# Re-ordering of Pool mask set-up, PSUM bank assignment and cross-engine waits in the sparse spiking MoE kernel

A Trainium2 kernel in raw Bass, reviewed for correctness before it was run.

## The reference

~~~python
import numpy as np
import jax
import jax.numpy as jnp
def _softmax(x, axis=-1):
    return jax.nn.softmax(x, axis=axis)
def _gelu(x):
    return jax.nn.gelu(x, approximate=True)
def _silu(x):
    return jax.nn.silu(x)
def _sigmoid(x):
    return jax.nn.sigmoid(x)
def _layernorm(x, axis=-1, eps=1e-05):
    m = jnp.mean(x, axis=axis, keepdims=True)
    v = jnp.var(x, axis=axis, keepdims=True)
    return (x - m) / jnp.sqrt(v + eps)
def _scatter_add(tgt, idx, src, axis=0):
    return tgt.at[idx].add(src)
def _segment_sum(src, seg, n):
    return jax.ops.segment_sum(src, seg, n)
kernel_name = 'mk_adaln_ffn_d1_seqx_r4_637a3e'
def setup_inputs(seed: int=0):
    np.random.seed(seed)
    _w = jnp.asarray
    def _rec_inputs():
        import jax
        import jax.numpy as jnp
        _rk = jax.random.key(seed)
        x = -0.000125 + 0.9999 * jax.random.normal(jax.random.fold_in(_rk, 1), (32, 64, 256), jnp.float32)
        _lenS = 64 - jax.random.randint(jax.random.fold_in(_rk, 7), (32,), 0, max(1, 64 // 4) + 1, jnp.int32)
        _lenS2 = 64 - jax.random.randint(jax.random.fold_in(_rk, 8), (32,), 0, max(1, 64 // 4) + 1, jnp.int32)
        cond_1024 = jax.random.uniform(jax.random.fold_in(_rk, 11), (32, 256), jnp.float32, 0.0, 0.999927)
        return (x, cond_1024)
    x, cond_1024 = _rec_inputs()
    def _L0_cond_setup():
        import jax, jax.numpy as jnp
        import numpy as np
        DT = 0.001
        key = jax.random.key(seed)
        k1, k2 = jax.random.split(key)
        inputs = jax.random.normal(k1, (16, 512, 256), dtype=jnp.float32)
        initial_state = jax.random.uniform(k2, (16, 256), dtype=jnp.float32)
        return {'inputs': inputs, 'initial_state': initial_state}
    _L0_cond_all = _L0_cond_setup()
    _L0_cond_in = {k: v for k, v in _L0_cond_all.items() if k in ()}
    del _L0_cond_all
    def _L0_ffn_setup():
        import jax, jax.numpy as jnp
        import numpy as np
        HID, FFN, E, K = (256, 1024, 8, 2)
        CAP_FACTOR = 1.25
        key = jax.random.key(seed)
        k1, k2, k3, k4 = jax.random.split(key, 4)
        B, T = (4, 512)
        x = jax.random.normal(k1, (B, T, HID), dtype=jnp.float32)
        router_w = jax.random.normal(k2, (E, HID), dtype=jnp.float32) * 0.02
        w1 = jax.random.normal(k3, (E, HID, FFN), dtype=jnp.float32) * 0.02
        w2 = jax.random.normal(k4, (E, FFN, HID), dtype=jnp.float32) * 0.02
        return {'x': x, 'router_w': router_w, 'w1': w1, 'w2': w2}
    _L0_ffn_all = _L0_ffn_setup()
    _L0_ffn_in = {k: v for k, v in _L0_ffn_all.items() if k in ('router_w', 'w1', 'w2')}
    del _L0_ffn_all
    return {'x': x, 'cond_1024': cond_1024, 'L0_ffn_router_w': _L0_ffn_in['router_w'], 'L0_ffn_w1': _L0_ffn_in['w1'], 'L0_ffn_w2': _L0_ffn_in['w2']}
def reference(x, cond_1024, L0_ffn_router_w, L0_ffn_w1, L0_ffn_w2):
    import jax
    import jax.numpy as jnp
    def _L0_cond_ref(inputs, initial_state):
        import jax, jax.numpy as jnp
        import numpy as np
        DT = 0.001
        rates = jax.nn.relu(inputs) * DT
        c = initial_state[:, None, :] + jnp.cumsum(rates, axis=1)
        fl = jnp.floor(c)
        prev = jnp.concatenate([jnp.floor(initial_state)[:, None, :], fl[:, :-1, :]], axis=1)
        spikes = fl - prev
        return spikes / DT
    def _L0_ffn_ref(x, router_w, w1, w2):
        import jax, jax.numpy as jnp
        import numpy as np
        HID, FFN, E, K = (256, 1024, 8, 2)
        CAP_FACTOR = 1.25
        B, T, H = x.shape
        N = B * T
        x_flat = x.reshape(N, H)
        C = max(1, int(CAP_FACTOR * N / E * K))
        logits = x_flat @ router_w.T
        probs = jax.nn.softmax(logits, axis=-1)
        top_v, top_i = jax.lax.top_k(probs, K)
        top_v = top_v / jnp.sum(top_v, axis=-1, keepdims=True)
        out = jnp.zeros_like(x_flat)
        for k in range(K):
            eid = top_i[:, k]
            gate = top_v[:, k]
            onehot = jax.nn.one_hot(eid, E, dtype=jnp.int32)
            pos = jnp.take_along_axis(jnp.cumsum(onehot, axis=0), eid[:, None], axis=1)[:, 0] - 1
            keep = pos < C
            slot = jnp.where(keep, eid * C + pos, E * C)
            buf = jnp.zeros((E * C + 1, H), dtype=x.dtype).at[slot].add(x_flat * keep[:, None].astype(x.dtype))
            expert_in = buf[:E * C].reshape(E, C, H)
            h = jax.nn.gelu(jnp.einsum('ech,ehf->ecf', expert_in, w1), approximate=False)
            y = jnp.einsum('ecf,efh->ech', h, w2)
            tok = y.reshape(E * C, H)[jnp.minimum(slot, E * C - 1)]
            out = out + tok * (gate * keep.astype(x.dtype))[:, None]
        return out.reshape(B, T, H)
    x = x + _L0_ffn_ref(_L0_cond_ref(x, cond_1024), L0_ffn_router_w, L0_ffn_w1, L0_ffn_w2)
    return x
_drawn_inputs = setup_inputs
def setup_inputs(seed=0):
    import zlib
    import numpy as np
    out = dict(_drawn_inputs(seed))
    spreads = {}
    factors = {}
    for name, (base, spread) in spreads.items():
        noise = np.random.default_rng([zlib.crc32(name.encode()), seed]).standard_normal(out[name].shape)
        drawn = base * np.exp(spread * noise) if base else spread * noise
        out[name] = jnp.asarray(drawn.astype(out[name].dtype))
    for name, factor in factors.items():
        out[name] = (out[name] * factor).astype(out[name].dtype)
    return out
~~~

## The kernel before

This version failed with a data race:

~~~text
RaceCondition: Serialization hazard (Pool instruction with Q7 core 2 writing SBUF partitions 32-47 then Pool instruction with Q7 core 0 writing SBUF partitions 32-47): the earlier instruction is Pool instruction #9 and engine Pool is only synchronized with Pool instructions through #5 when the current instruction issues; two Q7 cores both reading, or both writing, the same 16 SBUF partitions at the same time can corrupt data and hang the Pool engine (seen on trn2 hardware). Make the Pool engine wait for the earlier instruction's completion before it issues the current one.
Earlier instruction:
I-130 :  PL Memset out=[dt.float32@ident_set:[[128, 128], [1, 128]]] mode=Const constant=0  update:S[consts]++1
Current instruction:
I-135 :  PL TensorScalarAffineSelect out=[dt.bfloat16@ident3_set+1024:[[32, 32], [1, 32]]] in=[R[Pool_val_1065353216_136], dt.bfloat16@ident3_set+1024:[[32, 32], [1, 32]]] base=0 pattern=[[-1, 32]] channel_multiplier=1 compare_op=AluOpType.not_equal fill_value=nan  update:S[masks]++1
~~~

Parts that the change does not touch are left out, as marked.

~~~python
from contextlib import ExitStack
import concourse.bass as bass
import numpy as np
from concourse import mybir
F32 = mybir.dt.float32
BF16 = mybir.dt.bfloat16
I32 = mybir.dt.int32
U32 = mybir.dt.uint32
ALU = mybir.AluOpType
ACT = mybir.ActivationFunctionType
AX_X = mybir.AxisListType.X
P = 128
DT = np.float32(0.001)
SPIKE = float(np.float32(1.0) / DT)
TOP_K = 2
CAP_FACTOR = 1.25
HALF_ULP = 2.0 ** -25
RUN_MAX = 0.49
FAR = 4096.0
def adaln_ffn_kernel(nc, x, cond, router_w, w1, w2, out):
    B, T, H = x.shape
    E, _, FFN = w1.shape
    N = B * T
    TILES = N // P
    BPT = P // T
    KC = H // P
    FC = FFN // P
    CAP = max(1, int(CAP_FACTOR * N / E * TOP_K))
    ST = 2
    SLOTS = ST * P
    PAIRS = 80
    EVENTS = P
    JM = 8
    IDLE_TILES = -(-(SLOTS + PAIRS) // P)
    GROUPS = [(0, 1), (1, 3), (4, 4)]
    XG = TILES // 2
    GW = 2 * H
# ... lines 38 to 41 left out
    with ExitStack() as ctx:
        def sb(name, shape, dt=F32):
            return ctx.enter_context(nc.sbuf_tensor(name, shape, dt))
        def psum(name, shape, dt=F32):
            return ctx.enter_context(nc.psum_tensor(name, shape, dt))
        def sem(name):
            return ctx.enter_context(nc.semaphore(name))
# ... lines 49 to 75 left out
        RING = 4
        rate = sb("rate", [P, RING, 2, H])
        theta_tok = sb("theta_tok", [P, TILES, H])
        XW = H + 4
# ... lines 80 to 108 left out
        unused = sb("unused", [P, ST])
        base = sb("base", [P, ST, TOP_K * E])
        rank_s = sb("rank_s", [P, ST, TOP_K * E])
        kept = sb("kept", [P, ST, TOP_K * E])
        routed = sb("routed", [P, ST, 2 * E], BF16)
        pair_at = sb("pair_at", [P, ST, E])
        ev_end = sb("ev_end", [P, ST, E])
        ev_start = sb("ev_start", [P, ST, E])
        ev_start_b = sb("ev_start_b", [P, ST, E], BF16)
        top_sum = sb("top_sum", [P, ST])
        top_inv = sb("top_inv", [P, ST])
        gate1 = sb("gate1", [P, ST])
        gate2 = sb("gate2", [P, ST])
        gates_a = sb("gates_a", [P, ST, E])
        gates_b = sb("gates_b", [P, ST, E])
        gates = sb("gates", [P, ST, E])
        gates_r = sb("gates_r", [P, ST, E])
        pair_info = sb("pair_info", [P, ST, 6, E], BF16)
        to_pair = sb("to_pair", [P, ST, E, PAIRS], BF16)
        from_start = sb("from_start", [P, ST, E, EVENTS], BF16)
        from_end = sb("from_end", [P, ST, E, EVENTS], BF16)
        ev_pair = sb("ev_pair", [P, E, PAIRS])
        nth = sb("nth", [P, E])
        nth_hit = sb("nth_hit", [P, E, JM])
        nth_chan = sb("nth_chan", [P, E, JM])
        ev_chan = sb("ev_chan", [P, E])
        ev_far = sb("ev_far", [P, E])
        ev_row = sb("ev_row", [P, E])
# ... lines 137 to 150 left out
        NV = 8 + 1 + ST + 1 + 2 * ST * E
# ... lines 152 to 178 left out
        GQ = 4
        NQ = TILES // GQ
        V = 28
# ... lines 182 to 262 left out
        y_mm = sem("y_mm")
        y_add = sem("y_add")
        out_done = sem("out_done")
        CUM = [bank[i] for i in range(3)]
        DIF = [bank[3 + i] for i in range(3)]
        count_ps = bank[6][:, 0:TILES]
        within_ps = bank[6][:, 32:32 + TILES]
        total_ps_s = bank[6][:, 64:64 + TILES]
        slotsT_ps = [bank[k][:, 0:SLOTS] for k in range(KC)]
        slots_ps = [bank[2 + t][:, 0:H + 3] for t in range(ST)]
        logit_s = bank[4][:, 0:ST * E].rearrange("p (t e) -> p t e", t=ST)
        rank_ps_s = bank[5][:, 0:ST * 2 * E].rearrange("p (t e) -> p t e", t=ST)
        place_ps = bank[5][:, 64:64 + ST * 2 * E].rearrange("p (t e) -> p t e", t=ST)
        idle_ps = bank[7][0:PAIRS, 0:2]
        pair_ps = bank[7][0:PAIRS, 32:32 + 6 * E].rearrange("p (e i) -> p e i", e=E)
        verdict_ps = bank[7][0:1, 128:129]
        MAP = [bank[i % 2] for i in range(len(GROUPS))]
        HID = [[bank[2], bank[3]], [bank[4], bank[5]]]
        CH = FC // 2
        def map_ps(g):
            e0, ne = GROUPS[g]
            return (MAP[g][:, 0:ne * PAIRS].rearrange("p (e n) -> p e n", e=ne),
                    MAP[g][:, 400:400 + ne * (JM + 1)].rearrange("p (e n) -> p e n", e=ne))
        bias_set = sem("bias_set")
        warmed = sem("warmed")
        csum = bank[0][:, 0:KC * P].rearrange("p (k n) -> p k n", k=KC)
        logit = bank[1][:, 0:E]
        rank_ps = bank[2][:, 0:TOP_K * E]
        total_ps = bank[3][:, 0:TOP_K * E]
        block = ctx.enter_context(nc.Block())
        @block.sync
        def _(sp):
            quarter = TILES // 4
            for i in range(4):
                sp.dma_start(x_sb[:, i * quarter:(i + 1) * quarter, :],
                             x_tiles[:, i * quarter:(i + 1) * quarter, :]).then_inc(x_in[i], 16)
            for e in range(E):
                sp.dma_start(w2_sb[:, e, :, :], w2[e].rearrange("(f p) c -> p f c", p=P)).then_inc(w2_in[e], 16)
                if e == 1:
                    for i in range(4):
# ... lines 303 to 305 left out
            sp.wait_ge(added, 16 * E)
            sp.wait_ge(verdict_set, 1)
            with sp.If(sp.value_load(verdict[0:1, 0:1]) != P * NV):
                with sp.Fori(0, TILES) as j:
# ... lines 310 to 321 left out
        def _(pool):
            g = nc.gpsimd
            g.memset(ident3[:, :], 0.0).then_inc(consts, 1)
            g.memset(cum_seq[:, :], 1.0).then_inc(consts, 1)
            g.memset(step_seq[:, :], 0.0).then_inc(consts, 1)
            g.memset(cum_tile[:, :], 1.0).then_inc(consts, 1)
            g.memset(ident[:, :], 0.0).then_inc(consts, 1)
            pool.wait_ge(consts, 1)
            for i in range(3):
                g.affine_select(out=ident3[i * B:(i + 1) * B, :], in_=ident3[i * B:(i + 1) * B, :],
                                compare_op=ALU.not_equal, fill=1.0, base=0, pattern=[[-1, B]],
                                channel_multiplier=1).then_inc(masks, 1)
            pool.wait_ge(consts, 5)
            for m in (cum_seq, cum_tile):
                g.affine_select(out=m[:, :], in_=m[:, :], compare_op=ALU.is_ge, fill=0.0, base=0,
                                pattern=[[1, P]], channel_multiplier=-1).then_inc(consts, 1)
            g.affine_select(out=step_seq[:, :], in_=step_seq[:, :], compare_op=ALU.not_equal, fill=1.0, base=0,
                            pattern=[[-1, P]], channel_multiplier=1).then_inc(consts, 1)
            pool.wait_ge(consts, 8)
            g.memset(cum_seq[0:T, T:P], 0.0).then_inc(masks, 1)
            g.affine_select(out=step_seq[:, :], in_=step_seq[:, :], compare_op=ALU.not_equal, fill=-1.0, base=1,
                            pattern=[[-1, P]], channel_multiplier=1).then_inc(consts, 1)
            pool.wait_ge(consts, 9)
            g.memset(step_seq[0:T, T:P], 0.0).then_inc(masks, 1)
            g.affine_select(out=ident[:, :], in_=ident[:, :], compare_op=ALU.not_equal, fill=1.0, base=0,
                            pattern=[[-1, P]], channel_multiplier=1).then_inc(masks, 1)
            def count(out, pattern, base=0, step=0):
                return g.iota(out, pattern, base=base, channel_multiplier=step,
                              allow_small_or_imprecise_dtypes=True)
            g.memset(ones_b[:, :], 1.0).then_inc(masks, 1)
            count(slot1[:, :], [[1, SLOTS]], 1).then_inc(masks, 1)
            count(spikes[:, :, H], [[0, TILES]], step=1).then_inc(masks, 1)
            count(spikes[:, :, H + 1], [[1, TILES]]).then_inc(masks, 1)
            count(token1[:, :], [[P, IDLE_TILES]], 1, 1).then_inc(masks, 1)
            g.memset(carry[:, :], 1.0).then_inc(masks, 1)
            g.memset(before[:, 0:1], 0.0).then_inc(masks, 1)
            count(place[:, :], [[1, EVENTS]]).then_inc(masks, 1)
            count(eight[:, :], [[1, JM]]).then_inc(masks, 1)
            count(part[:, :], [[0, 1]], step=1).then_inc(masks, 1)
            count(slot_no[:, :], [[P, ST]], step=1).then_inc(masks, 1)
            count(row_base[:, :], [[H, E]], -1).then_inc(masks, 1)
            count(desc[:, :], [[-1, E]], E).then_inc(masks, 1)
            g.memset(first_two[:, :], 0.0).then_inc(consts, 1)
            g.memset(faults[:, XG:XG + 1], 0.0).then_inc(masks, 1)
            g.memset(pair_info[:, :, 5, :], 1.0).then_inc(masks, 1)
            pool.wait_ge(consts, 10)
            g.memset(first_two[:, 0:1], 1.0).then_inc(masks, 1)
            g.memset(first_two[:, E + 1:E + 2], 1.0).then_inc(masks, 1)
            half = E // 2
            for i in range(2):
                g.memset(w1_got[:, i * half:(i + 1) * half, :], 0.0).then_inc(cleared, 1)
            pool.wait_ge(cleared, 2)
            for n, (e0, ne) in enumerate(GROUPS):
                pool.wait_ge(indexed, n + 1)
                for e in range(e0, e0 + ne):
                    g.indirect_dma_start(
                        out=w1_got[:, e, :], out_offset=None, in_=w1_rows[:, :],
                        in_offset=bass.IndirectOffsetOnAxis(ap=w1_index[:, e:e + 1], axis=0),
                        bounds_check=E * H - 1, oob_is_err=False, compute_op=ALU.bypass).then_inc(w1_in[e], 16)
            pool.wait_ge(copied, 16)
            pool.wait_ge(paired, 1)
            for e in range(E):
                pool.wait_ge(y_set, e + 1)
                if e:
                    pool.wait_ge(added, 16 * e)
                g.indirect_dma_start(
                    out=out_rows[:, :], out_offset=bass.IndirectOffsetOnAxis(ap=out_index[:, e:e + 1], axis=0),
                    in_=y[:, e % 3, :], in_offset=None, compute_op=ALU.add).then_inc(added, 16)
            pool.wait_ge(added, 16 * E)
        MASKS = 24
        @block.tensor
        def _(pe):
            pe.wait_ge(theta_set, 1)
            for g in range(XG):
                if g >= 3:
                    pe.wait_ge(theta_out, g - 2)
                for i in range(2):
                    j = 2 * g + i
                    mm = nc.tensor.matmul(DIF[g % 3][:, i * H:(i + 1) * H],
                                          spread[:, BPT * j:BPT * (j + 1), :].rearrange("k b t -> k (b t)"),
                                          theta3[:, :], start=True, stop=True)
                mm.then_inc(thetas, 1)
            def cumulate(g):
                pe.wait_ge(rates, g + 1)
                if g >= 3:
                    pe.wait_ge(checked, g - 2)
                    pe.wait_ge(floored, g - 2)
                nc.tensor.matmul(CUM[g % 3][:, 0:GW], cum_seq[:, :],
                                 rate[:, g % RING, :, :].rearrange("p j c -> p (j c)"),
                                 start=True, stop=True).then_inc(cums, 1)
            def difference(g):
                pe.wait_ge(floored, g + 1)
                if g < 3:
                    pe.wait_ge(theta_out, min(XG, g + 6))
                else:
                    pe.wait_ge(spikes_out, g - 2)
                nc.tensor.matmul(DIF[g % 3][:, 0:GW], step_seq[:, :],
                                 floors[:, g % RING, :, :].rearrange("p j c -> p (j c)"),
                                 start=True, stop=True).then_inc(diffs, 1)
            pe.wait_ge(masks, 6)
            for g in range(XG):
                cumulate(g)
# ... lines 424 to 426 left out
            for k in range(KC):
                mm = nc.tensor.transpose(bank[7][:, k * E:(k + 1) * E], router_rows[:, k * P:(k + 1) * P], ident[0:E, 0:E])
            mm.then_inc(router_t, 1)
            difference(XG - 1)
            pe.wait_ge(summed, XG)
            nc.tensor.matmul(count_ps, step_seq[:, :], floor_sum[:, :], start=True, stop=True).then_inc(counts, 1)
            pe.wait_ge(act_set, 1)
            pe.wait_ge(masks, MASKS)
            nc.tensor.matmul(within_ps, cum_tile[:, :], active[:, :], start=True, stop=True)
            nc.tensor.matmul(total_ps_s, ones_b[:, :], active[:, :], start=True, stop=True).then_inc(prefixed, 1)
            pe.wait_ge(spikes_out, XG)
            pe.wait_ge(info_set, 1)
            for j in range(TILES):
                pe.wait_ge(slotted, j + 1)
# ... lines 441 to 443 left out
            mm.then_inc(compactT, 1)
            def compact_tile(j):
                for t in range(ST):
                    mm = nc.tensor.matmul(slots_ps[t], to_slot[:, j, t * P:(t + 1) * P], spikes[:, j, 0:H + 3],
# ... lines 448 to 451 left out
            pe.wait_ge(spikesT_out, KC)
            pe.wait_ge(router_out, 1)
            for t in range(ST):
                for k in range(KC):
# ... lines 456 to 462 left out
            for j in range(IDLE_TILES):
                mm = nc.tensor.matmul(idle_ps, to_idle[:, j, :], spikes[:, j, H:H + 2],
                                      start=(j == 0), stop=(j == IDLE_TILES - 1))
            mm.then_inc(idled, 1)
            def count_slots(dst, src):
                for t in range(ST):
                    mm = nc.tensor.matmul(dst[:, t, :], cum_tile[:, :], src[:, t, :], start=True, stop=(t == 0))
                    for before_t in range(t):
                        mm = nc.tensor.matmul(dst[:, t, :], ones_b[:, :], src[:, before_t, :],
                                              start=False, stop=(before_t == t - 1))
                return mm
            pe.wait_ge(chose, 1)
            count_slots(rank_ps_s, chosen).then_inc(ranked, 1)
            pe.wait_ge(routes, 1)
            count_slots(place_ps, routed).then_inc(placed, 1)
            for n, (e0, ne) in enumerate(GROUPS):
                pe.wait_ge(maps_set, n + 1)
                if n >= 2:
                    pe.wait_ge(map_out, n - 1)
                    pe.wait_ge(indexed, n - 1)
                to_map, to_info = map_ps(n)
                for e in range(e0, e0 + ne):
                    for dst, src in ((to_map[:, e - e0, :], to_pair[:, :, e, :]),
                                     (to_info[:, e - e0, 0:JM], chan_b[:, :, :]),
                                     (to_info[:, e - e0, JM:JM + 1], ev_start_b[:, :, e:e + 1])):
                        for i, edge in enumerate((from_start, from_end)):
                            for t in range(ST):
                                mm = nc.tensor.matmul(dst, edge[:, t, e, :], src[:, t, :],
                                                      start=(i == 0 and t == 0), stop=(i == 1 and t == ST - 1))
                mm.then_inc(mapped, 1)
            pe.wait_ge(info_set2, 1)
            for e in range(E):
                for t in range(ST):
                    mm = nc.tensor.matmul(pair_ps[:, e, :], to_pair[:, t, e, :], pair_info[:, t, :, e],
                                          start=(t == 0), stop=(t == ST - 1))
            mm.then_inc(pair_mm, 1)
            def hidden(e):
                pe.wait_ge(w1_in[e], 16)
                pe.wait_ge(map_out, [n for n, (e0, ne) in enumerate(GROUPS) if e0 <= e < e0 + ne][0] + 1)
                for half in range(2):
                    if e >= 2:
                        pe.wait_ge(h_done, 2 * (e - 2) + half + 1)
                    for i in range(CH):
                        f = half * CH + i
                        mm = nc.tensor.matmul(HID[e % 2][half][:, i * PAIRS:(i + 1) * PAIRS],
                                              w1_got[:, e, f * P:(f + 1) * P], ev_pair[:, e, :], start=True, stop=True)
                    mm.then_inc(h_ready, 1)
            def project(e):
                pe.wait_ge(w2_in[e], 16)
                if e >= 1:
                    pe.wait_ge(yT_out, e)
                for k in range(KC):
                    for f in range(FC):
                        if k == 0 and f % CH == 0:
                            pe.wait_ge(h_done, 2 * e + f // CH + 1)
                        mm = nc.tensor.matmul(bank[6][:, k * PAIRS:(k + 1) * PAIRS], w2_sb[:, e, f, k * P:(k + 1) * P],
                                              hT[:, e % 2, f, :], start=(f == 0), stop=(f == FC - 1))
                mm.then_inc(yT_ready, 1)
            def turn(e):
                pe.wait_ge(yT_out, e + 1)
                if e >= 1:
                    pe.wait_ge(y_set, e)
                for k in range(KC):
                    mm = nc.tensor.transpose(bank[7][0:PAIRS, 256 + k * P:256 + (k + 1) * P], yT[:, e % 2, k, :], ident[:, :])
                mm.then_inc(y_turned, 1)
            pe.wait_ge(summed_up, 1)
            hidden(0)
            nc.tensor.matmul(verdict_ps, fine_sum[:, :], carry_f[:, :], start=True, stop=True).then_inc(verdict_mm, 1)
            for e in range(E):
                if e + 1 < E:
                    hidden(e + 1)
                if e:
                    turn(e - 1)
                project(e)
            turn(E - 1)
            pe.wait_ge(added, 16 * E)
            pe.wait_ge(verdict_set, 1)
            with pe.If(pe.value_load(verdict[0:1, 0:1]) != P * NV):
                pe.sem_inc(y_mm, 1)
# ... lines 542 to 545 left out
                with pe.Fori(0, TILES) as j:
# ... lines 547 to 555 left out
                    nc.tensor.matmul(rank_ps, cum_tile[:, :], g_oh[:, :], start=True, stop=True)
                    nc.tensor.matmul(total_ps, ones_b[:, :], g_oh[:, :], start=True, stop=True).then_inc(g_ranks, 1)
                pe.wait_ge(g_routed, 1)
                with pe.Fori(0, E // 2) as pair:
# ... lines 560 to 581 left out
        def _(act):
            for i in range(3):
                act.dma_start(cond3[i * B:(i + 1) * B, :], cond).then_inc(small_in, 16)
            act.dma_start(router_rows[:, :], router_w).then_inc(small_in, 16)
            for g in range(XG):
                act.wait_ge(thetas, g + 1)
                nc.scalar.copy(theta_tok[:, 2 * g:2 * g + 2, :].rearrange("p j c -> p (j c)"), DIF[g % 3][:, 0:GW]).then_inc(theta_out, 1)
            def take_spikes(g):
                act.wait_ge(diffs, g + 1)
                nc.scalar.copy(spikes[:, 2 * g:2 * g + 2, 0:H], DIF[g % 3][:, 0:GW].rearrange("p (j c) -> p j c", j=2)).then_inc(spikes_out, 1)
            act.wait_ge(bias_set, 2)
            for g in range(XG):
                act.wait_ge(cums, g + 1)
                if g:
                    act.wait_ge(checked, g)
                nc.scalar.activation(over[:, :], CUM[g % 3][:, 0:GW], ACT.Relu, bias=run_max[:, :],
                                     accum_out=faults[:, g:g + 1]).then_inc(checked, 1)
                if g:
                    take_spikes(g - 1)
            take_spikes(XG - 1)
            nc.scalar.activation(warm[:, 1:2], warm[:, 0:1], ACT.Exp).then_inc(warmed, 1)
            for k in range(KC):
                act.wait_ge(compactT, 1)
                nc.scalar.activation(spikesT[:, k, :], slotsT_ps[k], ACT.Copy, scale=SPIKE).then_inc(spikesT_out, 1)
            act.wait_ge(shift_set, 1)
            nc.scalar.activation(expo[:, :, :], shifted[:, :, :], ACT.Exp).then_inc(exps, 1)
            act.wait_ge(warmed, 1)
            nc.scalar.activation(warm[:, 2:3], warm[:, 0:1], ACT.Gelu).then_inc(warmed, 1)
            for n, (e0, ne) in enumerate(GROUPS):
                act.wait_ge(mapped, n + 1)
                nc.scalar.copy(ev_pair[:, e0:e0 + ne, :], map_ps(n)[0]).then_inc(map_out, 1)
            for e in range(E):
                if e >= 2:
                    act.wait_ge(yT_ready, e - 1)
                for half in range(2):
                    act.wait_ge(h_ready, 2 * e + half + 1)
                    nc.scalar.activation(hT[:, e % 2, half * CH:(half + 1) * CH, :].rearrange("p f n -> p (f n)"),
                                         HID[e % 2][half][:, 0:CH * PAIRS], ACT.Gelu, scale=SPIKE).then_inc(h_done, 1)
            act.wait_ge(added, 16 * E)
            act.wait_ge(verdict_set, 1)
            with act.If(act.value_load(verdict[0:1, 0:1]) != P * NV):
                act.sem_inc(h_act, 1)
                with act.Fori(0, TILES) as j:
                    act.wait_ge(g_max, j + 1)
                    nc.scalar.activation(g_e[:, :], logit, ACT.Exp, bias=g_one[:, 1:2]).then_inc(g_exps, 1)
                with act.Fori(0, E * NQ) as step:
                    for f in range(FC):
                        act.wait_ge(h_mm, step * FC + f + 1)
                        if f == 0:
                            act.wait_ge(y_mm, step + 1)
                        nc.scalar.activation(g_h[:, f, :], bank[f % 2][:, 0:GQ * P], ACT.Gelu).then_inc(h_act, 1)
        @block.vector
        def _(dve):
            v = nc.vector
            steps = [0]
            def link(ins):
                steps[0] += 1
                ins.then_inc(vec, 1)
                dve.wait_ge(vec, steps[0])
            def loose(ins):
                steps[0] += 1
                ins.then_inc(vec, 1)
            v.memset(run_max[:, :], -RUN_MAX).then_inc(bias_set, 1)
            v.memset(warm[:, 0:1], 0.0).then_inc(bias_set, 1)
            loose(v.memset(carry_f[:, :], 1.0))
            dve.wait_ge(masks, 3)
            loose(v.tensor_copy(spread[:, :, :], ident3[:, :].unsqueeze(2).to_broadcast([3 * B, B, T])))
            dve.wait_ge(small_in, 64)
# ... lines 650 to 655 left out
            loose(v.tensor_copy(theta3[B:2 * B, :], theta_mid[B:2 * B, :]))
            v.tensor_tensor(theta3[2 * B:, :], theta_r[2 * B:, :], theta_mid[2 * B:, :], ALU.subtract).then_inc(theta_set, 1)
            def take_rates(g):
                dve.wait_ge(x_in[g // 2], 16)
                v.tensor_scalar(rate[:, g % RING, :, :], x_sb[:, 2 * g:2 * g + 2, :], 0.0, float(DT),
# ... lines 661 to 663 left out
            for g in range(XG):
                dve.wait_ge(cums, g + 1)
                dve.wait_ge(theta_out, g + 1)
                if g >= RING:
                    dve.wait_ge(diffs, g - RING + 1)
                v.tensor_tensor(floors[:, g % RING, :, :].rearrange("p j c -> p (j c)"), CUM[g % 3][:, 0:GW],
                                theta_tok[:, 2 * g:2 * g + 2, :].rearrange("p j c -> p (j c)"), ALU.is_ge).then_inc(floored, 1)
                if g + 2 < XG:
                    take_rates(g + 2)
                dve.wait_ge(floored, g + 1)
                with nc.allow_low_precision(reason="counts up to 256 are exact in bfloat16"):
                    v.tensor_reduce(floor_sum[:, 2 * g:2 * g + 2], floors[:, g % RING, :, :], AX_X, ALU.add).then_inc(summed, 1)
            dve.wait_ge(counts, 1)
            v.tensor_scalar(active[:, :], count_ps, 0.5, None, ALU.is_gt).then_inc(act_set, 1)
            v.tensor_copy(spikes[:, :, H + 2], count_ps).then_inc(info_set, 1)
            dve.wait_ge(act_set, 1)
            dve.wait_ge(masks, MASKS)
            dve.wait_ge(prefixed, 1)
            link(v.tensor_tensor_scan(before[:, 1:TILES + 1], carry[:, :], total_ps_s, 0.0, ALU.mult, ALU.add))
            link(v.tensor_tensor(rank_t[:, :], within_ps, before[:, 0:TILES], ALU.add))
            link(v.tensor_tensor(slot_of[:, :], rank_t[:, :], active[:, :], ALU.mult))
            for j in range(TILES):
                v.tensor_scalar(to_slot[:, j, :], slot1[:, :], slot_of[:, j:j + 1], None, ALU.is_equal).then_inc(slotted, 1)
            dve.wait_ge(router_t, 1)
            v.tensor_copy(routerT[:, :, :], bank[7][:, 0:KC * E].rearrange("p (k e) -> p k e", k=KC)).then_inc(router_out, 1)
            loose(v.tensor_tensor(idle_a[:, :], token1[:, :], rank_t[:, 0:IDLE_TILES], ALU.subtract))
            link(v.tensor_scalar(idle_b[:, :], active[:, 0:IDLE_TILES], -1.0, 1.0, ALU.mult, ALU.add))
            link(v.tensor_tensor(idle_rank[:, :], idle_a[:, :], idle_b[:, :], ALU.mult))
            for j in range(IDLE_TILES):
                ins = v.tensor_scalar(to_idle[:, j, :], slot1[:, 0:PAIRS], idle_rank[:, j:j + 1], None, ALU.is_equal)
            ins.then_inc(idle_set, 1)
            loose(v.tensor_scalar(unused[:, :], slot_no[:, :], before[:, TILES:TILES + 1], FAR, ALU.is_ge, ALU.mult))
            C = XG
# ... lines 697 to 705 left out
            v.tensor_tensor(shifted[:, :, :], logit_s, top_l[:, :].unsqueeze(2).to_broadcast([P, ST, E]),
                            ALU.subtract).then_inc(shift_set, 1)
            dve.wait_ge(exps, 1)
            for t in range(ST):
# ... lines 710 to 715 left out
            for k in range(TOP_K):
                v.tensor_tensor(chosen[:, :, k * E:(k + 1) * E], eight[:, :].unsqueeze(1).to_broadcast([P, ST, E]),
                                best_f[:, :, k].unsqueeze(2).to_broadcast([P, ST, E]), ALU.is_equal).then_inc(chose, 1)
            dve.wait_ge(compact, 1)
            for t in range(ST):
# ... lines 721 to 726 left out
            dve.wait_ge(vec, steps[0])
            dve.wait_ge(chose, TOP_K)
            dve.wait_ge(ranked, 1)
            link(v.tensor_tensor(rank_s[:, :, :], rank_ps_s, base[:, :, :], ALU.add))
# ... lines 731 to 737 left out
            for t in range(ST):
                loose(v.max(chan[:, t, :], keyed[:, t, :]))
            dve.wait_ge(vec, steps[0])
            link(v.tensor_copy(chan_b[:, :, :], chan[:, :, :]))
            dve.wait_ge(routes, 1)
            dve.wait_ge(placed, 1)
            link(v.tensor_copy(ev_end[:, :, :], place_ps[:, :, E:2 * E]))
            loose(v.tensor_tensor(pair_at[:, :, :], place_ps[:, :, 0:E], routed[:, :, 0:E], ALU.mult))
            link(v.tensor_tensor(ev_start[:, :, :], ev_end[:, :, :], routed[:, :, E:2 * E], ALU.subtract))
            link(v.tensor_copy(ev_start_b[:, :, :], ev_start[:, :, :]))
            def make_maps(n):
                e0, ne = GROUPS[n]
                for e in range(e0, e0 + ne):
                    for t in range(ST):
                        v.tensor_scalar(from_start[:, t, e, :], place[:, :], ev_start[:, t, e:e + 1], None, ALU.is_ge)
                        v.tensor_scalar(from_end[:, t, e, :], place[:, :], ev_end[:, t, e:e + 1], -1.0, ALU.is_ge, ALU.mult)
                        ins = v.tensor_scalar(to_pair[:, t, e, :], slot1[:, 0:PAIRS], pair_at[:, t, e:e + 1], None, ALU.is_equal)
                ins.then_inc(maps_set, 1)
            def make_indices(n):
                e0, ne = GROUPS[n]
                es = slice(e0, e0 + ne)
                _, info = map_ps(n)
                dve.wait_ge(mapped, n + 1)
                link(v.tensor_scalar(nth[:, es], info[:, :, JM], -1.0, part[:, 0:1], ALU.mult, ALU.add))
                link(v.tensor_tensor(nth_hit[:, es, :], eight[:, :].unsqueeze(1).to_broadcast([P, ne, JM]),
                                     nth[:, es].unsqueeze(2).to_broadcast([P, ne, JM]), ALU.is_equal))
                link(v.tensor_tensor(nth_chan[:, es, :], info[:, :, 0:JM], nth_hit[:, es, :], ALU.mult))
                link(v.tensor_reduce(ev_chan[:, es], nth_chan[:, es, :], AX_X, ALU.add))
                loose(v.tensor_scalar(ev_far[:, es], ev_chan[:, es], 0.0, FAR, ALU.is_equal, ALU.mult))
                link(v.tensor_tensor(ev_row[:, es], ev_chan[:, es], row_base[:, es], ALU.add))
                v.tensor_tensor(w1_index[:, es], ev_row[:, es], ev_far[:, es], ALU.add).then_inc(indexed, 1)
            make_maps(0)
            link(v.tensor_tensor(top_sum[:, :], best[:, :, 0], best[:, :, 1], ALU.add))
# ... lines 771 to 781 left out
            dve.wait_ge(vec, steps[0])
            link(v.tensor_tensor(gates[:, :, :], gates_a[:, :, :], gates_b[:, :, :], ALU.add))
            link(v.tensor_copy(pair_info[:, :, 0, :], gates[:, :, :]))
            link(v.tensor_tensor(gates_r[:, :, :], gates[:, :, :], pair_info[:, :, 0, :], ALU.subtract))
            link(v.tensor_copy(pair_info[:, :, 1, :], gates_r[:, :, :]))
            loose(v.tensor_tensor(pair_info[:, :, 2, :], gates_r[:, :, :], pair_info[:, :, 1, :], ALU.subtract))
            for i in range(2):
                ins = v.tensor_copy(pair_info[:, :, 3 + i, :], slot_info[:, :, i].unsqueeze(2).to_broadcast([P, ST, E]))
                if i == 0:
                    loose(ins)
            ins.then_inc(info_set2, 1)
            link(v.tensor_scalar(chan_hit[:, :, :], chan[:, :, :], 0.0, None, ALU.is_gt))
            link(v.tensor_reduce(hits[:, :], chan_hit[:, :, :], AX_X, ALU.add))
            loose(v.tensor_tensor(faults[:, C:C + ST], hits[:, :], slot_info[:, :, 2], ALU.not_equal))
            C += ST
            for ends, room in ((0, PAIRS), (E, EVENTS)):
                loose(v.tensor_scalar(faults[:, C:C + ST * E].rearrange("p (t e) -> p t e", t=ST),
                                      place_ps[:, :, ends:ends + E], -float(room), None, ALU.add))
                C += ST * E
            assert C == NV
            dve.wait_ge(vec, steps[0])
            dve.wait_ge(checked, XG)
            link(v.tensor_scalar(fine[:, :], faults[:, :], 0.0, None, ALU.is_le))
            v.tensor_reduce(fine_sum[:, :], fine[:, :], AX_X, ALU.add).then_inc(summed_up, 1)
            dve.wait_ge(idled, 1)
            link(v.tensor_copy(idle_in[:, :], idle_ps))
            link(v.scalar_tensor_tensor(idle_row[:, :], idle_in[:, 1:2], float(P), idle_in[:, 0:1], ALU.mult, ALU.add))
            dve.wait_ge(pair_mm, 1)
            link(v.tensor_copy(pairs[:, :, :], pair_ps))
            loose(v.tensor_scalar(pair_free[:, :], pairs[:, :, 5], -1.0, 1.0, ALU.mult, ALU.add))
            loose(v.scalar_tensor_tensor(pair_row[:, :], pairs[:, :, 4], float(P), pairs[:, :, 3], ALU.mult, ALU.add))
            link(v.tensor_tensor(pair_a[:, :], pairs[:, :, 0], pairs[:, :, 1], ALU.add))
            loose(v.tensor_tensor(pair_gate[:, :], pair_a[:, :], pairs[:, :, 2], ALU.add))
            v.scalar_tensor_tensor(out_index[:, :], pair_free[:, :], idle_row[:, 0:1], pair_row[:, :],
                                   ALU.mult, ALU.add).then_inc(paired, 1)
            dve.wait_ge(vec, steps[0])
            def take_yT(e):
                dve.wait_ge(yT_ready, e + 1)
                if e >= 2:
                    dve.wait_ge(y_turned, e - 1)
                v.tensor_copy(yT[:, e % 2, :, :].rearrange("p k n -> p (k n)"), bank[6][:, 0:KC * PAIRS]).then_inc(yT_out, 1)
            def take_y(e):
                dve.wait_ge(y_turned, e + 1)
                if e >= 3:
                    dve.wait_ge(added, 16 * (e - 2))
                v.tensor_scalar(y[:, e % 3, :], bank[7][0:PAIRS, 256:256 + H], pair_gate[:, e:e + 1], None,
                                ALU.mult).then_inc(y_set, 1)
            dve.wait_ge(verdict_mm, 1)
            link(v.tensor_copy(fine_all[:, :], verdict_ps))
            v.tensor_copy(verdict[:, :], fine_all[:, :]).then_inc(verdict_set, 1)
            for e in range(E):
                take_yT(e)
                take_y(e)
            dve.wait_ge(added, 16 * E)
            dve.wait_ge(verdict_set, 1)
            with dve.If(dve.value_load(verdict[0:1, 0:1]) != P * NV):
                dve.sem_inc(g_rates, 1)
                dve.sem_inc(y_add, 1)
                dve.wait_ge(turned, 1)
                setup = [0]
                def set_up(ins):
                    setup[0] += 1
                    ins.then_inc(turned_out, 1)
# ... lines 845 to 851 left out
                with dve.Fori(0, TILES) as j:
                    done = [0]
                    def link(ins):
                        done[0] += 1
                        ins.then_inc(g_vec, 1)
                        dve.wait_ge(g_vec, j * V + done[0])
                    one = lambda n: g_one[:, n:n + 1]
                    dve.wait_ge(gx_in, j * 16 + 16)
                    v.tensor_scalar(g_rate[:, :], g_x[:, :], 0.0, float(DT), ALU.max, ALU.mult).then_inc(g_rates, 1)
                    dve.wait_ge(g_cums, j + 1)
                    for k in range(KC):
# ... lines 863 to 915 left out
_INS = ["x", "cond_1024", "L0_ffn_router_w", "L0_ffn_w1", "L0_ffn_w2"]
_OUTS = [((32, 64, 256), "float32")]
def kernel(**inputs):
# ... lines 919 to 924 left out
    for name in _INS:
        a = _np.ascontiguousarray(inputs[name])
        arrays[f"in_{name}_dram"] = a
        args.append(nc.dram_tensor(f"in_{name}_dram", a.shape, _mybir.dt.from_np(a.dtype), kind="ExternalInput").ap())
    for i, (shape, dtype) in enumerate(_OUTS):
        dt = _mybir.dt.from_np(_np.dtype(dtype))
        args.append(nc.dram_tensor(f"out_{i}_dram", shape, dt, kind="ExternalOutput").ap())
# ... lines 932 to 935 left out
~~~

## The change

The change makes every shared access in the raw-semaphore kernel explicitly ordered. Pool now waits on its own memsets before the partition-offset `ident3` selects, and on the selects after them. Vector and Scalar reads of one PSUM bank are serialised or replaced by a single copy into SBUF (`places`, `ev_maps`). The small prefix, verdict, projection and transpose outputs move to banks that are free at that point, and projection and transpose now alternate between two banks each. Several wait counts (`MASKS`, `theta_out`, `chose`) are set to the exact number of producers.

~~~diff
--- before.py
+++ after.py
@@ -111,9 +111,9 @@
         rank_s = sb("rank_s", [P, ST, TOP_K * E])
         kept = sb("kept", [P, ST, TOP_K * E])
         routed = sb("routed", [P, ST, 2 * E], BF16)
         pair_at = sb("pair_at", [P, ST, E])
-        ev_end = sb("ev_end", [P, ST, E])
+        places = sb("places", [P, ST, 2 * E])
         ev_start = sb("ev_start", [P, ST, E])
         ev_start_b = sb("ev_start_b", [P, ST, E], BF16)
         top_sum = sb("top_sum", [P, ST])
         top_inv = sb("top_inv", [P, ST])
@@ -126,9 +126,9 @@
         pair_info = sb("pair_info", [P, ST, 6, E], BF16)
         to_pair = sb("to_pair", [P, ST, E, PAIRS], BF16)
         from_start = sb("from_start", [P, ST, E, EVENTS], BF16)
         from_end = sb("from_end", [P, ST, E, EVENTS], BF16)
-        ev_pair = sb("ev_pair", [P, E, PAIRS])
+        ev_maps = [sb(f"ev_maps{n}", [P, ne * (PAIRS + JM + 1)]) for n, (_, ne) in enumerate(GROUPS)]
         nth = sb("nth", [P, E])
         nth_hit = sb("nth_hit", [P, E, JM])
         nth_chan = sb("nth_chan", [P, E, JM])
         ev_chan = sb("ev_chan", [P, E])
@@ -265,25 +265,29 @@
         out_done = sem("out_done")
         CUM = [bank[i] for i in range(3)]
         DIF = [bank[3 + i] for i in range(3)]
         count_ps = bank[6][:, 0:TILES]
-        within_ps = bank[6][:, 32:32 + TILES]
-        total_ps_s = bank[6][:, 64:64 + TILES]
+        within_ps = bank[7][:, 32:32 + TILES]
+        total_ps_s = bank[7][:, 64:64 + TILES]
         slotsT_ps = [bank[k][:, 0:SLOTS] for k in range(KC)]
         slots_ps = [bank[2 + t][:, 0:H + 3] for t in range(ST)]
         logit_s = bank[4][:, 0:ST * E].rearrange("p (t e) -> p t e", t=ST)
         rank_ps_s = bank[5][:, 0:ST * 2 * E].rearrange("p (t e) -> p t e", t=ST)
         place_ps = bank[5][:, 64:64 + ST * 2 * E].rearrange("p (t e) -> p t e", t=ST)
         idle_ps = bank[7][0:PAIRS, 0:2]
         pair_ps = bank[7][0:PAIRS, 32:32 + 6 * E].rearrange("p (e i) -> p e i", e=E)
-        verdict_ps = bank[7][0:1, 128:129]
+        verdict_ps = bank[0][0:1, 0:1]
         MAP = [bank[i % 2] for i in range(len(GROUPS))]
         HID = [[bank[2], bank[3]], [bank[4], bank[5]]]
         CH = FC // 2
-        def map_ps(g):
+        YT = [bank[6], bank[0]]
+        YR = [bank[7][0:PAIRS, 256:256 + H], bank[1][0:PAIRS, 256:256 + H]]
+        def maps_of(g, src=None):
             e0, ne = GROUPS[g]
-            return (MAP[g][:, 0:ne * PAIRS].rearrange("p (e n) -> p e n", e=ne),
-                    MAP[g][:, 400:400 + ne * (JM + 1)].rearrange("p (e n) -> p e n", e=ne))
+            flat = MAP[g] if src is None else src[g]
+            size = ne * PAIRS
+            return (flat[:, 0:size].rearrange("p (e n) -> p e n", e=ne),
+                    flat[:, size:size + ne * (JM + 1)].rearrange("p (e n) -> p e n", e=ne))
         bias_set = sem("bias_set")
         warmed = sem("warmed")
         csum = bank[0][:, 0:KC * P].rearrange("p (k n) -> p k n", k=KC)
         logit = bank[1][:, 0:E]
@@ -325,14 +329,14 @@
             g.memset(cum_seq[:, :], 1.0).then_inc(consts, 1)
             g.memset(step_seq[:, :], 0.0).then_inc(consts, 1)
             g.memset(cum_tile[:, :], 1.0).then_inc(consts, 1)
             g.memset(ident[:, :], 0.0).then_inc(consts, 1)
-            pool.wait_ge(consts, 1)
+            pool.wait_ge(consts, 5)
             for i in range(3):
                 g.affine_select(out=ident3[i * B:(i + 1) * B, :], in_=ident3[i * B:(i + 1) * B, :],
                                 compare_op=ALU.not_equal, fill=1.0, base=0, pattern=[[-1, B]],
                                 channel_multiplier=1).then_inc(masks, 1)
-            pool.wait_ge(consts, 5)
+            pool.wait_ge(masks, 3)
             for m in (cum_seq, cum_tile):
                 g.affine_select(out=m[:, :], in_=m[:, :], compare_op=ALU.is_ge, fill=0.0, base=0,
                                 pattern=[[1, P]], channel_multiplier=-1).then_inc(consts, 1)
             g.affine_select(out=step_seq[:, :], in_=step_seq[:, :], compare_op=ALU.not_equal, fill=1.0, base=0,
@@ -387,9 +391,9 @@
                 g.indirect_dma_start(
                     out=out_rows[:, :], out_offset=bass.IndirectOffsetOnAxis(ap=out_index[:, e:e + 1], axis=0),
                     in_=y[:, e % 3, :], in_offset=None, compute_op=ALU.add).then_inc(added, 16)
             pool.wait_ge(added, 16 * E)
-        MASKS = 24
+        MASKS = 23
         @block.tensor
         def _(pe):
             pe.wait_ge(theta_set, 1)
             for g in range(XG):
@@ -404,16 +408,15 @@
             def cumulate(g):
                 pe.wait_ge(rates, g + 1)
                 if g >= 3:
                     pe.wait_ge(checked, g - 2)
-                    pe.wait_ge(floored, g - 2)
                 nc.tensor.matmul(CUM[g % 3][:, 0:GW], cum_seq[:, :],
                                  rate[:, g % RING, :, :].rearrange("p j c -> p (j c)"),
                                  start=True, stop=True).then_inc(cums, 1)
             def difference(g):
                 pe.wait_ge(floored, g + 1)
                 if g < 3:
-                    pe.wait_ge(theta_out, min(XG, g + 6))
+                    pe.wait_ge(theta_out, XG - (XG - 1 - g) % 3)
                 else:
                     pe.wait_ge(spikes_out, g - 2)
                 nc.tensor.matmul(DIF[g % 3][:, 0:GW], step_seq[:, :],
                                  floors[:, g % RING, :, :].rearrange("p j c -> p (j c)"),
@@ -430,8 +433,9 @@
             difference(XG - 1)
             pe.wait_ge(summed, XG)
             nc.tensor.matmul(count_ps, step_seq[:, :], floor_sum[:, :], start=True, stop=True).then_inc(counts, 1)
             pe.wait_ge(act_set, 1)
+            pe.wait_ge(router_out, 1)
             pe.wait_ge(masks, MASKS)
             nc.tensor.matmul(within_ps, cum_tile[:, :], active[:, :], start=True, stop=True)
             nc.tensor.matmul(total_ps_s, ones_b[:, :], active[:, :], start=True, stop=True).then_inc(prefixed, 1)
             pe.wait_ge(spikes_out, XG)
@@ -470,18 +474,17 @@
                     for before_t in range(t):
                         mm = nc.tensor.matmul(dst[:, t, :], ones_b[:, :], src[:, before_t, :],
                                               start=False, stop=(before_t == t - 1))
                 return mm
-            pe.wait_ge(chose, 1)
+            pe.wait_ge(chose, TOP_K)
             count_slots(rank_ps_s, chosen).then_inc(ranked, 1)
             pe.wait_ge(routes, 1)
             count_slots(place_ps, routed).then_inc(placed, 1)
             for n, (e0, ne) in enumerate(GROUPS):
                 pe.wait_ge(maps_set, n + 1)
                 if n >= 2:
                     pe.wait_ge(map_out, n - 1)
-                    pe.wait_ge(indexed, n - 1)
-                to_map, to_info = map_ps(n)
+                to_map, to_info = maps_of(n)
                 for e in range(e0, e0 + ne):
                     for dst, src in ((to_map[:, e - e0, :], to_pair[:, :, e, :]),
                                      (to_info[:, e - e0, 0:JM], chan_b[:, :, :]),
                                      (to_info[:, e - e0, JM:JM + 1], ev_start_b[:, :, e:e + 1])):
@@ -497,37 +500,41 @@
                                           start=(t == 0), stop=(t == ST - 1))
             mm.then_inc(pair_mm, 1)
             def hidden(e):
                 pe.wait_ge(w1_in[e], 16)
-                pe.wait_ge(map_out, [n for n, (e0, ne) in enumerate(GROUPS) if e0 <= e < e0 + ne][0] + 1)
+                n = [n for n, (e0, ne) in enumerate(GROUPS) if e0 <= e < e0 + ne][0]
+                pe.wait_ge(map_out, n + 1)
+                ev_pair = maps_of(n, ev_maps)[0][:, e - GROUPS[n][0], :]
                 for half in range(2):
                     if e >= 2:
                         pe.wait_ge(h_done, 2 * (e - 2) + half + 1)
                     for i in range(CH):
                         f = half * CH + i
                         mm = nc.tensor.matmul(HID[e % 2][half][:, i * PAIRS:(i + 1) * PAIRS],
-                                              w1_got[:, e, f * P:(f + 1) * P], ev_pair[:, e, :], start=True, stop=True)
+                                              w1_got[:, e, f * P:(f + 1) * P], ev_pair, start=True, stop=True)
                     mm.then_inc(h_ready, 1)
             def project(e):
                 pe.wait_ge(w2_in[e], 16)
-                if e >= 1:
-                    pe.wait_ge(yT_out, e)
+                if e >= 2:
+                    pe.wait_ge(yT_out, e - 1)
+                if e == 1:
+                    pe.wait_ge(verdict_set, 1)
                 for k in range(KC):
                     for f in range(FC):
                         if k == 0 and f % CH == 0:
                             pe.wait_ge(h_done, 2 * e + f // CH + 1)
-                        mm = nc.tensor.matmul(bank[6][:, k * PAIRS:(k + 1) * PAIRS], w2_sb[:, e, f, k * P:(k + 1) * P],
+                        mm = nc.tensor.matmul(YT[e % 2][:, k * PAIRS:(k + 1) * PAIRS], w2_sb[:, e, f, k * P:(k + 1) * P],
                                               hT[:, e % 2, f, :], start=(f == 0), stop=(f == FC - 1))
                 mm.then_inc(yT_ready, 1)
             def turn(e):
                 pe.wait_ge(yT_out, e + 1)
-                if e >= 1:
-                    pe.wait_ge(y_set, e)
+                if e >= 2:
+                    pe.wait_ge(y_set, e - 1)
                 for k in range(KC):
-                    mm = nc.tensor.transpose(bank[7][0:PAIRS, 256 + k * P:256 + (k + 1) * P], yT[:, e % 2, k, :], ident[:, :])
+                    mm = nc.tensor.transpose(YR[e % 2][:, k * P:(k + 1) * P], yT[:, e % 2, k, :], ident[:, :])
                 mm.then_inc(y_turned, 1)
+            hidden(0)
             pe.wait_ge(summed_up, 1)
-            hidden(0)
             nc.tensor.matmul(verdict_ps, fine_sum[:, :], carry_f[:, :], start=True, stop=True).then_inc(verdict_mm, 1)
             for e in range(E):
                 if e + 1 < E:
                     hidden(e + 1)
@@ -590,9 +597,9 @@
                 act.wait_ge(diffs, g + 1)
                 nc.scalar.copy(spikes[:, 2 * g:2 * g + 2, 0:H], DIF[g % 3][:, 0:GW].rearrange("p (j c) -> p j c", j=2)).then_inc(spikes_out, 1)
             act.wait_ge(bias_set, 2)
             for g in range(XG):
-                act.wait_ge(cums, g + 1)
+                act.wait_ge(floored, g + 1)
                 if g:
                     act.wait_ge(checked, g)
                 nc.scalar.activation(over[:, :], CUM[g % 3][:, 0:GW], ACT.Relu, bias=run_max[:, :],
                                      accum_out=faults[:, g:g + 1]).then_inc(checked, 1)
@@ -608,9 +615,9 @@
             act.wait_ge(warmed, 1)
             nc.scalar.activation(warm[:, 2:3], warm[:, 0:1], ACT.Gelu).then_inc(warmed, 1)
             for n, (e0, ne) in enumerate(GROUPS):
                 act.wait_ge(mapped, n + 1)
-                nc.scalar.copy(ev_pair[:, e0:e0 + ne, :], map_ps(n)[0]).then_inc(map_out, 1)
+                nc.scalar.copy(ev_maps[n][:, :], MAP[n][:, 0:ne * (PAIRS + JM + 1)]).then_inc(map_out, 1)
             for e in range(E):
                 if e >= 2:
                     act.wait_ge(yT_ready, e - 1)
                 for half in range(2):
@@ -672,8 +679,10 @@
                     take_rates(g + 2)
                 dve.wait_ge(floored, g + 1)
                 with nc.allow_low_precision(reason="counts up to 256 are exact in bfloat16"):
                     v.tensor_reduce(floor_sum[:, 2 * g:2 * g + 2], floors[:, g % RING, :, :], AX_X, ALU.add).then_inc(summed, 1)
+            dve.wait_ge(router_t, 1)
+            v.tensor_copy(routerT[:, :, :], bank[7][:, 0:KC * E].rearrange("p (k e) -> p k e", k=KC)).then_inc(router_out, 1)
             dve.wait_ge(counts, 1)
             v.tensor_scalar(active[:, :], count_ps, 0.5, None, ALU.is_gt).then_inc(act_set, 1)
             v.tensor_copy(spikes[:, :, H + 2], count_ps).then_inc(info_set, 1)
             dve.wait_ge(act_set, 1)
@@ -683,10 +692,8 @@
             link(v.tensor_tensor(rank_t[:, :], within_ps, before[:, 0:TILES], ALU.add))
             link(v.tensor_tensor(slot_of[:, :], rank_t[:, :], active[:, :], ALU.mult))
             for j in range(TILES):
                 v.tensor_scalar(to_slot[:, j, :], slot1[:, :], slot_of[:, j:j + 1], None, ALU.is_equal).then_inc(slotted, 1)
-            dve.wait_ge(router_t, 1)
-            v.tensor_copy(routerT[:, :, :], bank[7][:, 0:KC * E].rearrange("p (k e) -> p k e", k=KC)).then_inc(router_out, 1)
             loose(v.tensor_tensor(idle_a[:, :], token1[:, :], rank_t[:, 0:IDLE_TILES], ALU.subtract))
             link(v.tensor_scalar(idle_b[:, :], active[:, 0:IDLE_TILES], -1.0, 1.0, ALU.mult, ALU.add))
             link(v.tensor_tensor(idle_rank[:, :], idle_a[:, :], idle_b[:, :], ALU.mult))
             for j in range(IDLE_TILES):
@@ -740,25 +747,25 @@
             dve.wait_ge(vec, steps[0])
             link(v.tensor_copy(chan_b[:, :, :], chan[:, :, :]))
             dve.wait_ge(routes, 1)
             dve.wait_ge(placed, 1)
-            link(v.tensor_copy(ev_end[:, :, :], place_ps[:, :, E:2 * E]))
-            loose(v.tensor_tensor(pair_at[:, :, :], place_ps[:, :, 0:E], routed[:, :, 0:E], ALU.mult))
-            link(v.tensor_tensor(ev_start[:, :, :], ev_end[:, :, :], routed[:, :, E:2 * E], ALU.subtract))
+            link(v.tensor_copy(places[:, :, :], place_ps))
+            loose(v.tensor_tensor(pair_at[:, :, :], places[:, :, 0:E], routed[:, :, 0:E], ALU.mult))
+            link(v.tensor_tensor(ev_start[:, :, :], places[:, :, E:2 * E], routed[:, :, E:2 * E], ALU.subtract))
             link(v.tensor_copy(ev_start_b[:, :, :], ev_start[:, :, :]))
             def make_maps(n):
                 e0, ne = GROUPS[n]
                 for e in range(e0, e0 + ne):
                     for t in range(ST):
                         v.tensor_scalar(from_start[:, t, e, :], place[:, :], ev_start[:, t, e:e + 1], None, ALU.is_ge)
-                        v.tensor_scalar(from_end[:, t, e, :], place[:, :], ev_end[:, t, e:e + 1], -1.0, ALU.is_ge, ALU.mult)
+                        v.tensor_scalar(from_end[:, t, e, :], place[:, :], places[:, t, E + e:E + e + 1], -1.0, ALU.is_ge, ALU.mult)
                         ins = v.tensor_scalar(to_pair[:, t, e, :], slot1[:, 0:PAIRS], pair_at[:, t, e:e + 1], None, ALU.is_equal)
                 ins.then_inc(maps_set, 1)
             def make_indices(n):
                 e0, ne = GROUPS[n]
                 es = slice(e0, e0 + ne)
-                _, info = map_ps(n)
-                dve.wait_ge(mapped, n + 1)
+                _, info = maps_of(n, ev_maps)
+                dve.wait_ge(map_out, n + 1)
                 link(v.tensor_scalar(nth[:, es], info[:, :, JM], -1.0, part[:, 0:1], ALU.mult, ALU.add))
                 link(v.tensor_tensor(nth_hit[:, es, :], eight[:, :].unsqueeze(1).to_broadcast([P, ne, JM]),
                                      nth[:, es].unsqueeze(2).to_broadcast([P, ne, JM]), ALU.is_equal))
                 link(v.tensor_tensor(nth_chan[:, es, :], info[:, :, 0:JM], nth_hit[:, es, :], ALU.mult))
@@ -784,8 +791,10 @@
             link(v.tensor_copy(pair_info[:, :, 0, :], gates[:, :, :]))
             link(v.tensor_tensor(gates_r[:, :, :], gates[:, :, :], pair_info[:, :, 0, :], ALU.subtract))
             link(v.tensor_copy(pair_info[:, :, 1, :], gates_r[:, :, :]))
             loose(v.tensor_tensor(pair_info[:, :, 2, :], gates_r[:, :, :], pair_info[:, :, 1, :], ALU.subtract))
+            dve.wait_ge(idled, 1)
+            link(v.tensor_copy(idle_in[:, :], idle_ps))
             for i in range(2):
                 ins = v.tensor_copy(pair_info[:, :, 3 + i, :], slot_info[:, :, i].unsqueeze(2).to_broadcast([P, ST, E]))
                 if i == 0:
                     loose(ins)
@@ -795,17 +804,15 @@
             loose(v.tensor_tensor(faults[:, C:C + ST], hits[:, :], slot_info[:, :, 2], ALU.not_equal))
             C += ST
             for ends, room in ((0, PAIRS), (E, EVENTS)):
                 loose(v.tensor_scalar(faults[:, C:C + ST * E].rearrange("p (t e) -> p t e", t=ST),
-                                      place_ps[:, :, ends:ends + E], -float(room), None, ALU.add))
+                                      places[:, :, ends:ends + E], -float(room), None, ALU.add))
                 C += ST * E
             assert C == NV
             dve.wait_ge(vec, steps[0])
             dve.wait_ge(checked, XG)
             link(v.tensor_scalar(fine[:, :], faults[:, :], 0.0, None, ALU.is_le))
             v.tensor_reduce(fine_sum[:, :], fine[:, :], AX_X, ALU.add).then_inc(summed_up, 1)
-            dve.wait_ge(idled, 1)
-            link(v.tensor_copy(idle_in[:, :], idle_ps))
             link(v.scalar_tensor_tensor(idle_row[:, :], idle_in[:, 1:2], float(P), idle_in[:, 0:1], ALU.mult, ALU.add))
             dve.wait_ge(pair_mm, 1)
             link(v.tensor_copy(pairs[:, :, :], pair_ps))
             loose(v.tensor_scalar(pair_free[:, :], pairs[:, :, 5], -1.0, 1.0, ALU.mult, ALU.add))
@@ -818,14 +825,14 @@
             def take_yT(e):
                 dve.wait_ge(yT_ready, e + 1)
                 if e >= 2:
                     dve.wait_ge(y_turned, e - 1)
-                v.tensor_copy(yT[:, e % 2, :, :].rearrange("p k n -> p (k n)"), bank[6][:, 0:KC * PAIRS]).then_inc(yT_out, 1)
+                v.tensor_copy(yT[:, e % 2, :, :].rearrange("p k n -> p (k n)"), YT[e % 2][:, 0:KC * PAIRS]).then_inc(yT_out, 1)
             def take_y(e):
                 dve.wait_ge(y_turned, e + 1)
                 if e >= 3:
                     dve.wait_ge(added, 16 * (e - 2))
-                v.tensor_scalar(y[:, e % 3, :], bank[7][0:PAIRS, 256:256 + H], pair_gate[:, e:e + 1], None,
+                v.tensor_scalar(y[:, e % 3, :], YR[e % 2], pair_gate[:, e:e + 1], None,
                                 ALU.mult).then_inc(y_set, 1)
             dve.wait_ge(verdict_mm, 1)
             link(v.tensor_copy(fine_all[:, :], verdict_ps))
             v.tensor_copy(verdict[:, :], fine_all[:, :]).then_inc(verdict_set, 1)
~~~

## The check

The check is the build for the chip, then a run in the instruction-level simulator with its race detector on. The run must end, and the outputs must be finite and agree with the reference within bounds. The ways it can end:

A. it passes
B. a data race: two accesses to the same memory (SBUF, PSUM or DRAM) that nothing orders, a PSUM bank conflict among them
C. a semaphore race: a wait that different increments can meet, or an increment or clear that is not ordered with a wait and can change what the wait sees
D. deadlock or hang: instructions wait on each other for ever, whether the build finds the cycle, the simulator stops, or the run times out
E. NaN or inf turns up in an output or on the way
F. wrong values: finite, but they differ from the reference by more than the check allows
G. a read of memory that was never written or still holds another tile's data, or an access out of bounds
H. the build refuses the kernel: no space, an operand or instruction that the hardware rules do not allow, or a check of the builder such as low-precision accumulation
I. the chip stops the program with an error

## The review, before the run

**Pool set-up, the reported hazard.** The `ident3` selects start at partitions 0, 32 and 64, so Q7 cores 0 and 1 write partitions that other cores wrote in the memsets. `pool.wait_ge(consts, 5)` now covers all five memsets. `pool.wait_ge(masks, 3)` closes the selects before full-height work resumes. The three selects touch disjoint partitions, and every later Pool instruction starts at partition 0. Closed.

**`masks` count.** The increments are 3 selects, 2 corner memsets, `ident`, `ones_b`, `slot1`, two `spikes` columns, `token1`, `carry`, `before`, `place`, `eight`, `part`, `slot_no`, `row_base`, `desc`, `faults`, `pair_info` and 2 for `first_two`. That is 23, so `MASKS = 23` is reachable; 24 was not. `consts` reaches 10, as waited.

**CUM banks 0-2.** PE writes, DVE reads after `cums`, and ACT reads after `floored, g + 1`. PE reuses a bank after `checked, g - 2`. Dropping PE's own `floored` wait is safe because `checked` now implies it.

**DIF banks 3-5.** `XG - (XG - 1 - g) % 3` gives 7, 8, 6 for g = 0, 1, 2. The last theta users of those banks are groups 6, 7, 5. Exact. Later groups wait `spikes_out, g - 2`.

**Bank 6.** `count_ps` is read twice by DVE. PE waits `info_set` long before `project(0)`.

**Bank 7.**
- The router transposes are read by `routerT`, and PE waits `router_out` before `within_ps`. DVE waits `router_t` before `counts`, and PE raises it earlier, so there is no cycle.
- Prefix reads precede `slotted`, which precedes `idle_ps`.
- The `idle_in` copy precedes `info_set2`, which gates `pair_ps`.
- The `pairs` copy precedes `yT_out`, which gates `turn(0)`.

**Banks 0 and 1, maps.** Only ACT reads them now. Group widths are 89, 267 and 356 columns, under 512 and fully written before the copy. Group 2 waits `map_out, 1`. `make_indices` and `hidden` wait `map_out, n + 1`.

**Verdict in bank 0.** `hidden(0)` only waits `map_out, 1`, so the ordering against ACT's read of `MAP[2]` must come from elsewhere. No `make_indices` call is visible after the gates section, so the group 2 call must sit in the omitted lines 771 to 781. It waits `map_out, 3` ahead of `summed_up`, which PE waits on. `project(1)` then waits `verdict_set`. Closed by transitive order.

**Alternating YT and YR.** `project(e)` waits `yT_out, e - 1` and `turn(e)` waits `y_set, e - 1`; both free the use from two trips earlier. `yT` is freed by `y_turned, e - 1`, `y` by `added, 16 * (e - 2)`, and `hT` by `yT_ready, e - 1`. Walking e = 0, 1, 2 through PE, ACT, DVE and Pool shows no cycle.

**HID banks 2-5.** `hidden(0)` now runs before `summed_up`. DVE's reads of `slots_ps` feed `chan`, which comes before `maps_set`. `place_ps` is copied once into `places`, and the later room checks read SBUF, so bank 5 is free for `hidden(1)`.

**`chose`.** Two increments, and PE now waits `TOP_K`.

**Shapes and numerics.** The `places` pointer slice is [P, 1]. `maps_of` reshapes match. Only integer counts pass through the new copies. No arithmetic changes. SBUF grows by about 350 bytes per partition; the remaining room is not visible.

**Least trust.** The omitted producers deserve it most. `pool.wait_ge(copied, 16)` is right only if the output pre-copy in lines 303-305 is one DMA; they follow a `for i in range(4)`. `routes` must have a single increment after both halves of `routed`. Neither is touched by the change, and no visible line contradicts them.

A 0.60, B 0.20, C 0.05, D 0.04, E 0.01, F 0.04, G 0.02, H 0.03, I 0.01

Forecast: A

## The result

The version passed the check.

## Why

**Pool cores.** The earlier run decides this place. It stopped on a Pool memset of `ident` and a later select on `ident3`. Two Q7 cores wrote partitions 32-47, and the wait covered only the first memset. Now `pool.wait_ge(consts, 5)` stands before the three selects, so all five memsets are done. `pool.wait_ge(masks, 3)` stands after them, before the full-height selects. Without that second wait, by reading, the same hazard would return with the roles swapped (not run).

**`masks` total.** The visible increments add up to 23, and `MASKS = 23`. By the same lines 24 would leave PE and DVE waiting for ever (not run; the earlier run stopped before this could show).

**CUM banks.** DVE reads on `cums`, then ACT reads on `act.wait_ge(floored, g + 1)`, so the two never read one bank together. PE may drop its own `floored` wait because `checked` now follows it. Leaving ACT on `cums` would let both engines read one bank at once.

**DIF banks.** N = 2048 gives 16 tiles and XG = 8. `XG - (XG - 1 - g) % 3` is 7, 8, 6. The last theta groups in those banks are 6, 7 and 5, so the counts are exact. The old `min(XG, g + 6)` gave 6, 7, 8, one short for g = 0 and g = 1 (by reading; not run).

**Bank 7.** Its uses run in a chain:
- The router transposes are read before `router_out`, on which PE waits before `within_ps`.
- The prefix reads come before `slotted`, which comes before `idle_ps`.
- `idle_in` is copied before `info_set2`, which gates `pair_ps`.
- `pairs` is copied before `yT_out`, which gates `turn(0)`.

The `routerT` copy had to move together with PE's new wait. DVE waits for `prefixed` ahead of the old position. PE would have waited for `router_out` ahead of raising `prefixed`. Each would have waited for the other (not run).

**Map banks.** ACT copies maps and info in one instruction, and DVE reads `ev_maps` after `map_out`. ACT is thus the only reader of banks 0 and 1 there. The widths are 89, 267 and 356 columns, all below 512.

**Verdict in bank 0.** ACT reads the third map group from the same bank. DVE must pass `dve.wait_ge(map_out, n + 1)` for n = 2 before it raises `summed_up`, on which PE waits. The `make_indices` calls are in lines left out. Pool needs `indexed` at 3 before the DMAs that lead to `added`, so on the main path the calls can only lie in lines 771 to 781. `project(1)` reuses bank 0 only after `verdict_set`.

**Two banks for project and turn.** `yT_out, e - 1` and `y_set, e - 1` free the use of trip e - 2. The first write of `turn(1)` into bank 1 follows `hidden(1)`, which waited for `map_out` 2.

**Not settled.** The earlier run shows only the Pool hazard. Which of the other old spots would have been reported is by reading. Whether the fallback under the verdict `If` ran is not shown, and the omitted producers can be judged only by the pass.

## On a chip

The Trainium skill's DMA page says that a scatter with accumulate-add keeps only one addend where one DMA repeats a destination row. A chip run therefore depends on `out_index` sending spare pairs to idle rows, on whatever data it meets. No chip run is shown, and the skill's ScalarE page says that results from the activation tables are not fp32-exact and should be measured where a kernel needs better.

## The review in hindsight

The forecast was right. What carried it was working the counts out (23 increments, and 7, 8, 6 for the DIF banks) and closing the least obvious order, the verdict matmul against ACT's read of `MAP[2]`. The review saw that `hidden(0)` does not give that order. It found the order through `make_indices` and `summed_up`, placing the call in the omitted lines because no visible line makes it.

Two steps were thinner than the rest. For the alternating PSUM banks the review argued the two-trip reuse. The first write of `turn(1)` into bank 1, after the maps, is covered by the `map_out` wait in `hidden(1)` and also by `summed_up`; the review named both waits but did not apply them to that write. It also credited `places` with freeing bank 5 for `hidden(1)`. The old room checks already came before `summed_up`, and PE waits for that before `hidden(1)`, so the copy is not what decides there. Neither gap touches the result.

## What to carry to other kernels

When a small output moves to another PSUM bank, list every reader and writer of that bank in order and find the wait between each two on different engines, the first use after the old owner included. The Trainium skill's PSUM page counts two reads by different engines in one bank and quadrant at the same time as a collision, so chain the readers or let one engine copy for both. When a wait is added ahead of an existing signal, check that its producer does not itself wait for that signal, directly or through other waits. On Pool, an instruction that starts at a later partition can put a different Q7 core on partitions that a nearby Pool instruction also touches, so check for a completed wait between the two, both before and after it.
